# A change to a kernel

A Trainium2 kernel in Tile for eight cores. Each change is traced through the code before it is run; then its result is given, and at the end why.

## The inputs

From the reference program:

~~~python
kernel_name = 'mk_adaln_d1_jaxref_r8_7c14a1'
~~~

The reference program's inputs, by name, type and shape, before any split over the cores:

~~~text
L0_attn_x: bfloat16 [8, 512, 128]
L0_attn_A: bfloat16 [64, 64]
L0_attn_Bw: bfloat16 [64, 128]
L0_attn_Bb: bfloat16 [64]
L0_attn_Cw: bfloat16 [128, 64]
L0_attn_Cb: bfloat16 [128]
L0_attn_Dw: bfloat16 [128, 128]
L0_attn_Db: bfloat16 [128]
L0_attn_W_ih: bfloat16 [384, 128]
L0_attn_b_ih: bfloat16 [384]
L0_attn_W_hh: bfloat16 [384, 128]
L0_attn_b_hh: bfloat16 [384]
L0_attn_proj_w: bfloat16 [128, 128]
L0_attn_proj_b: bfloat16 [128]
L0_attn_gate_w: bfloat16 [2, 128]
L0_attn_gate_b: bfloat16 [2]
L0_ffn_gate_w: bfloat16 [8, 128]
L0_ffn_w1: bfloat16 [8, 128, 512]
L0_ffn_b1: bfloat16 [8, 512]
L0_ffn_w2: bfloat16 [8, 512, 128]
L0_ffn_b2: bfloat16 [8, 128]
L0_c: bfloat16 [8, 128]
L0_wmod: bfloat16 [128, 768]
~~~

## The kernel

This version passes the check below.

~~~python
from contextlib import ExitStack
from concourse import mybir
import concourse.bass as bass
from concourse.masks import make_identity
F32 = mybir.dt.float32
BF = mybir.dt.bfloat16
F16 = mybir.dt.float16
I32 = mybir.dt.int32
AF = mybir.ActivationFunctionType
ALU = mybir.AluOpType
AX = mybir.AxisListType
ET = mybir.EngineType
CORES = ("core_a", "core_b", "hbm")
T = 512
D = 128
NG = 12
WU = 48
C = 8
NJ = 32
TOL_G = 2.0 ** -3.5
TOL_S = 2.0 ** -3
def input_shard_spec():
    return {"L0_attn_x": (CORES, None, None), "L0_c": (CORES, None)}
def kernel(tc, ins, outs):
    nc = tc.nc
    out = outs[0]
    g = lambda n: ins["L0_attn_" + n]
    te, ve, se, gp, sy = nc.tensor, nc.vector, nc.scalar, nc.gpsimd, nc.sync
    with ExitStack() as ctx:
        cp = ctx.enter_context(tc.tile_pool(name="const", bufs=1))
        wk = ctx.enter_context(tc.tile_pool(name="work", bufs=2))
        pp = ctx.enter_context(tc.tile_pool(name="psum", bufs=1, space=bass.MemoryType.PSUM))
        def bank(tag, shape, dt=F32):
            return pp.tile(shape, dt, name=tag, tag=tag)
        def toks(i, off=0):
            lo = off + 256 * (i // 2) + i % 2
            return slice(lo, lo + 255, 2)
        def load(eng, name, shape, src):
            t = cp.tile(shape, BF, name=name)
            dst = t[:].rearrange("p (a b) d -> p a (b d)", b=2) if name == "x" else t[:]
            eng.dma_start(out=dst, in_=src)
            return t
        order = tc.manual_schedule(engines={ET.PE, ET.Activation, ET.DVE, ET.Pool})
        order.__enter__()
        zer = cp.tile([128, 4, 128], F16, name="zer")
        ve.memset(zer[:], 0.0)
        eps = cp.tile([128, 1], F32, name="eps")
        ve.memset(eps[:], 1e-5)
        x = load(sy, "x", [128, 4, D], ins["L0_attn_x"][0].rearrange("(a p b) d -> p a b d", p=128, b=2).rearrange("p a b d -> p a (b d)"))
        wmod = load(gp, "wmod", [128, 768], ins["L0_wmod"][:, :])
        wih = load(se, "wih", [128, 3, D], g("W_ih")[:, :].rearrange("(c p) d -> p c d", p=128))
        ccol = load(sy, "ccol", [128, 1], ins["L0_c"][0].unsqueeze(1))
        se.preload_act_table_set("natural_log_exp_and_others")
        whh = load(se, "whh", [128, 3, D], g("W_hh")[:, :].rearrange("(c p) d -> p c d", p=128))
        bih = load(sy, "bih", [1, 384], g("b_ih")[:].unsqueeze(0))
        bhh = load(sy, "bhh", [1, 384], g("b_hh")[:].unsqueeze(0))
        sBw = load(sy, "sBw", [64, D], g("Bw")[:, :])
        sA = load(sy, "sA", [64, 2, 64], g("A")[:, :].unsqueeze(1).to_broadcast([64, 2, 64]))
        bbr = load(sy, "bbr", [1, 2, 64], g("Bb")[:].unsqueeze(0).unsqueeze(0).to_broadcast([1, 2, 64]))
        idb = cp.tile([128, 128], BF, name="idb")
        make_identity(nc, idb[:])
        sDw = load(sy, "sDw", [128, D], g("Dw")[:, :])
        sPw = load(sy, "sPw", [128, D], g("proj_w")[:, :])
        sCw = load(sy, "sCw", [128, 2, 64], g("Cw")[:, :].unsqueeze(1).to_broadcast([128, 2, 64]))
        sgw = load(sy, "sgw", [2, D], g("gate_w")[:, :])
        cbr = load(sy, "cbr", [128, 1], g("Cb")[:].unsqueeze(1))
        dbr = load(sy, "dbr", [128, 1], g("Db")[:].unsqueeze(1))
        pbr = load(sy, "pbr", [128, 1], g("proj_b")[:].unsqueeze(1))
        gbr = load(sy, "gbr", [1, 2], g("gate_b")[:].unsqueeze(0))
        fgw = load(sy, "fgw", [8, D], ins["L0_ffn_gate_w"][:, :])
        b1r = load(sy, "b1r", [32, D], ins["L0_ffn_b1"][:, :].rearrange("e (c p) -> (e c) p", p=128))
        b2r = load(sy, "b2r", [8, D], ins["L0_ffn_b2"][:, :])
        w2 = load(sy, "w2", [128, 32, D], ins["L0_ffn_w2"][:, :, :].rearrange("e (c p) h -> p (e c) h", p=128))
        w1 = load(sy, "w1", [128, 8, 512], ins["L0_ffn_w1"][:, :, :].rearrange("e h f -> h e f"))
        ones = cp.tile([1, D], BF, name="ones")
        gp.memset(ones[:], 1.0)
        half = cp.tile([1, 1], BF, name="half")
        gp.memset(half[:], 0.5)
        idh = cp.tile([128, 128], F16, name="idh")
        gp.tensor_copy(idh[:], idb[:])
        atb = cp.tile([128, 128], BF, name="atb")
        gp.memset(atb[:], 0.0)
        bxp = cp.tile([128, WU + 256], F16, name="bxp")
        G = [cp.tile([128, T + 2], F16, name=f"G{i}") for i in range(2)]
        for t_ in G:
            gp.memset(t_[:, 0:2], 0.0)
        GL = G[(NG - 1) % 2]
        INJ = cp.tile([128, 4, 4, 128], F16, name="INJ")
        nw = cp.tile([128, 192], F16, name="nw")
        idf = cp.tile([128, 128], F32, name="idf")
        w8 = cp.tile([128, 8], F32, name="w8")
        oneb = cp.tile([128, 1], BF, name="oneb")
        nid = nw[:, 64:192]
        gp.memset(nw[:], 0.0)
        gp.tensor_scalar(nid, idh[:], -1.0, None, ALU.mult)
        gp.tensor_copy(idf[:], idb[:])
        gp.memset(oneb[:], 1.0)
        zt = [[cp.tile([128, 130], F16, name=f"z{j}_{q}") for q in range(2)] for j in range(4)]
        hT = cp.tile([128, T], F16, name="hT")
        wihT = cp.tile([128, 3, D], BF, name="wihT")
        whhT = cp.tile([128, 3, D], BF, name="whhT")
        bwT = cp.tile([128, 64], BF, name="bwT")
        oW = cp.tile([128, 3, D], F16, name="oW")
        cwT, dwT, pwT = oW[:, 0, :], oW[:, 1, :], oW[:, 2, :]
        gwT = cp.tile([128, 2], BF, name="gwT")
        fb_ = cp.tile([128, 40], F32, name="fb_")
        fgT, b1T = fb_[:, 0:8], fb_[:, 8:40]
        modc = cp.tile([128, 6], F32, name="modc")
        bcol = cp.tile([128, 7], F32, name="bcol")
        gcol = cp.tile([128, 2], F32, name="gcol")
        sgn = cp.tile([128, 2], F32, name="sgn")
        dg = cp.tile([128, 2, D], F16, name="dg")
        gbB = cp.tile([128, D], F32, name="gbB")
        on = cp.tile([128, 128], F16, name="on")
        gp.memset(on[:], 1.0)
        gx = cp.tile([128, 4, 2], F32, name="gx")
        ybr = cp.tile([1, 2, D], F16, name="ybr")
        w2g = cp.tile([128, 32, D], BF, name="w2g")
        b2g = cp.tile([8, D], F16, name="b2g")
        S = cp.tile([128, 256], F16, name="S")
        Sw = cp.tile([128, NJ], F16, name="Sw")
        Shi = cp.tile([128, 256], BF, name="Shi")
        Slo = cp.tile([128, 256], BF, name="Slo")
        st = cp.tile([128, 4, 6], F32, name="st")
        mv = cp.tile([128, 4, 2], F32, name="mv")
        sd = cp.tile([128, 4], F32, name="sd")
        rs = cp.tile([128, 4], F32, name="rs")
        xn = cp.tile([128, 4, D], F16, name="xn")
        csb = cp.tile([128, 1], F16, name="csb")
        cc_ = cp.tile([128, 3], F32, name="cc_")
        def keep_clock(n, tag="X3"):
            warm = bank(tag, [128, 512])
            for _ in range(n):
                te.matmul(warm[:], zer[:, 0, :], zer[:].rearrange("p a b -> p (a b)"), start=True, stop=True)
        keep_clock(6)
        wtp = bank("ZA", [128, 3, D], BF)
        for k in range(3):
            te.transpose(wtp[:, k, :], wih[:, k, :], idb[:])
        keep_clock(1)
        wtq = bank("s0", [128, 3, D], BF)
        for k in range(3):
            te.transpose(wtq[:, k, :], whh[:, k, :], idb[:])
        keep_clock(1)
        for i in range(4):
            ve.bn_stats(st[:, i, :], x[:, i, :])
        ve.tensor_scalar(cc_[:, 0:1], ccol[:], -80.0, None, ALU.max)
        for i in range(4):
            ve.bn_aggr(mv[:, i, :], st[:, i, :])
        se.activation(cc_[:, 1:2], cc_[:, 0:1], AF.Exp, scale=-1.0)
        se.activation(sd[:], mv[:, :, 1], AF.Ln, bias=eps[:])
        ve.tensor_copy(wihT[:, 0:2, :], wtp[:, 0:2, :])
        ve.tensor_scalar(cc_[:, 1:2], cc_[:, 1:2], 1.0, None, ALU.add)
        ve.tensor_copy(wihT[:, 2, :], wtp[:, 2, :])
        ve.reciprocal(cc_[:, 2:3], cc_[:, 1:2])
        ve.tensor_scalar(csb[:], ccol[:], cc_[:, 2:3], None, ALU.mult)
        se.activation(rs[:], sd[:], AF.Exp, scale=-0.5)
        se.preload_act_table_set("silu_and_others")
        mcp = bank("X0", [128, 16])
        for k, j in enumerate((1, 4, 0, 3, 2, 5)):
            te.matmul(mcp[:, k:k + 1], wmod[:, j * D:(j + 1) * D], csb[:, 0:1], start=True, stop=True)
        xtp = [bank(z_, [128, 256], F16) for z_ in ("ZB", "ZA")]
        for i in (3, 0, 1, 2):
            (gp if i == 3 else ve).tensor_scalar(xn[:, i, :], x[:, i, :], mv[:, i, 0:1], rs[:, i:i + 1], ALU.subtract, ALU.mult)
        for i in (0, 1, 2, 3):
            te.transpose(xtp[i // 2][:, i % 2 * D:(i % 2 + 1) * D], xn[:, i, :], idh[:])
        ve.tensor_scalar(modc[:, 0:2], mcp[:, 0:2], 1.0, None, ALU.add)
        ve.tensor_copy(modc[:, 2:6], mcp[:, 2:6])
        for j in range(4):
            for q in range(2):
                gp.memset(zt[j][q][:, 0:2], 0.0)
        for e in range(8):
            gp.memset(w8[:, e:e + 1], float(8 - e))
        mcq = bank("X1", [128, 16])
        one_, hf_ = ones[:, 0:1], half[:, 0:1]
        col = lambda row, q: row[:, q * D:(q + 1) * D]
        for k, (rows, wt) in enumerate((
                ((col(bih, 0), col(bhh, 0)), one_), ((col(bih, 1), col(bhh, 1)), one_), ((col(bih, 2),), one_),
                ((col(bhh, 2),), hf_), ((bbr[:].rearrange("o a b -> o (a b)"),), one_),
                ((col(bih, 0), col(bhh, 0)), hf_), ((col(bih, 1), col(bhh, 1)), hf_))):
            for m, row in enumerate(rows):
                te.matmul(mcq[:, k:k + 1], row, wt, start=m == 0, stop=m == len(rows) - 1)
        stp = bank("s1", [128, 128], BF)
        te.transpose(stp[:, 64:128], sBw[:], idb[0:64, 0:64])
        te.transpose(stp[:, 0:64], sA[:].rearrange("m a k -> m (a k)"), idb[0:64, 0:64])
        keep_clock(1)
        ile = lambda ap: ap.rearrange("d (q p) -> d p q", q=2)
        two = lambda ap: ap.rearrange("d (p q) -> d p q", q=2)
        ve.tensor_scalar(two(hT[:, 0:256]), ile(xtp[0][:]), modc[:, 0:1], modc[:, 2:3], ALU.mult, ALU.add)
        se.activation(two(hT[:, 256:512]), ile(xtp[1][:]), AF.Identity, bias=modc[:, 2:3], scale=modc[:, 0:1])
        se.copy(whhT[:, 0:2, :], wtq[:, 0:2, :])
        se.copy(bcol[:], mcq[:, 0:7])
        ve.tensor_copy(bwT[:], stp[:, 64:128])
        ve.tensor_copy(atb[0:64, 0:64], stp[0:64, 0:64])
        ve.tensor_copy(atb[64:128, 64:128], stp[64:128, 0:64])
        ve.tensor_scalar(whhT[:, 2, :], wtq[:, 2, :], 0.5, None, ALU.mult)
        for j in range(3):
            gp.tensor_copy(INJ[:, j, 0, :], bcol[:, 3:4].to_broadcast([128, 128]))
        state = [None]
        step_no = [-WU]
        live = {}
        last = []
        def ssm_pe():
            s = step_no[0]
            if s >= C:
                return
            if "ssm" not in live:
                live["ssm"] = bank("s1", [128, 2, NJ])
            p = live["ssm"][:, s % 2, :]
            i0 = WU + s
            te.matmul(p, idh[:], bxp[:, i0:i0 + 8 * (NJ - 1) + 1:8], start=True, stop=state[0] is None)
            if state[0] is not None:
                te.matmul(p, atb[:], state[0], start=False, stop=True)
            live["p"] = p
        def ssm_act():
            s = step_no[0]
            if s >= C:
                return
            step_no[0] += 1
            if s >= 0:
                o = S[:, s:s + 8 * (NJ - 1) + 1:8]
            elif s == -1:
                o = Sw[:]
            else:
                o = wk.tile([128, NJ], F16, name="ss")[:]
            last.append(se.activation(o, live["p"], AF.Silu))
            state[0] = o
        first = cp.tile([128, 2, 4, 128], F16, name="first")
        X = {}
        Z = [bank(z_, [128, 4, 128]) for z_ in ("ZA", "ZB")]
        U = {}
        NU = 4 * NG
        def unit(u):
            if u not in U:
                j = u % 4
                U[u] = {q: wk.tile([128, 128], F16, name=f"{q}{j}")[:] for q in ("tr", "tz", "zc", "pm", "nn")}
                U[u]["z"] = zt[j][(u // 4) % 2]
                if u < 4:
                    U[u]["tr"], U[u]["tz"] = first[:, 0, u, :], first[:, 1, u, :]
            return U[u]
        def zr(u, q):
            return Z[(u + 1 + q) % 2][:, 2 * ((u % 4) // 2) + q, :]
        def pe_inj(u):
            if 4 <= u < NU:
                if u % 4 not in X:
                    X[u % 4] = bank(f"X{u % 4}", [128, 2, 128])
                te.matmul(X[u % 4][:], idh[:], INJ[:, u % 4, 0:2, :], start=True, stop=False, skip_group_check=True)
        def keep_warm(u, n):
            for _ in range(n):
                te.matmul(X[u % 4][:], zer[:, 0, :], zer[:, 0:2, :], start=False, stop=False, skip_group_check=True)
        def pe_w(u):
            if 4 <= u < NU:
                k, j = u // 4, u % 4
                hp = G[(k - 1) % 2][:, 128 * j + 1:128 * j + 129]
                te.matmul(X[j][:, 1, :], whhT[:, 0, :], hp, start=False, stop=False, skip_group_check=True)
                te.matmul(X[j][:, 0, :], whhT[:, 2, :], hp, start=False, stop=True, skip_group_check=True)
        def pe_wz(u):
            if 4 <= u < NU:
                k, j = u // 4, u % 4
                hp = G[(k - 1) % 2][:, 128 * j + 1:128 * j + 129]
                te.matmul(zr(u, 0), idh[:], INJ[:, j, 2, :], start=True, stop=False, skip_group_check=True)
                te.matmul(zr(u, 0), whhT[:, 1, :], hp, start=False, stop=True, skip_group_check=True)
        def act_r(u):
            if 4 <= u < NU:
                j, t_ = u % 4, unit(u)
                se.activation(t_["tr"], X[j][:, 1, :], AF.Tanh, scale=0.5)
        def act_z(u):
            if 4 <= u < NU:
                j, t_ = u % 4, unit(u)
                se.activation(t_["tz"], zr(u, 0), AF.Tanh, scale=0.5)
        def pool_zc(u):
            if 0 <= u < NU:
                gp.tensor_scalar(unit(u)["zc"], unit(u)["tz"], -0.5, 0.5, ALU.mult, ALU.add)
        def pool_zz(u):
            if 0 <= u < NU:
                gp.tensor_scalar(unit(u)["z"][:, 2:130], unit(u)["tz"], 0.5, 0.5, ALU.mult, ALU.add)
        def dve_pm(u):
            if 4 <= u < NU:
                j, t_ = u % 4, unit(u)
                ve.scalar_tensor_tensor(t_["pm"], t_["tr"], 1.0, X[j][:, 0, :], ALU.add, ALU.mult)
            elif u < 4:
                ve.tensor_scalar(unit(u)["pm"], unit(u)["tr"], 1.0, bcol[:, 3:4], ALU.add, ALU.mult)
        def pe_injn(u):
            if 0 <= u < NU:
                te.matmul(zr(u, 1), idh[:], INJ[:, u % 4, 3, :], start=True, stop=False, skip_group_check=True)
        def pe_pm(u):
            if 0 <= u < NU:
                te.matmul(zr(u, 1), idh[:], unit(u)["pm"], start=False, stop=True, skip_group_check=True)
        def act_n(u):
            if 0 <= u < NU:
                last.append(se.activation(unit(u)["nn"], zr(u, 1), AF.Tanh))
        def dve_b(u):
            if 0 <= u:
                t_, lo = unit(u), 128 * (u % 4)
                ve.tensor_tensor(G[(u // 4) % 2][:, lo + 2:lo + 130], t_["zc"], t_["nn"], ALU.mult)
        def dve_scan(u):
            if 0 <= u:
                g_ = G[(u // 4) % 2][:, 128 * (u % 4) + 1:128 * (u % 4) + 130]
                ve.tensor_tensor_scan(g_, unit(u)["z"][:, 1:130], g_, 0.0, ALU.mult, ALU.add)
        flag = cp.tile([1, 1], I32, name="flag")
        def okays():
            ve.tensor_scalar(okb[:], okt[:], 1.0, None, ALU.is_le)
        def decide():
            tot = bank("X1", [128, 2 * D])
            for q in range(3):
                live["tot"] = te.matmul(tot[0:1, 0:1], okb[:, q:q + 1], oneb[:], start=q == 0, stop=q == 2)
            last.append(se.copy(flag[:], tot[0:1, 0:1]))
            te.matmul(tot[:, D:], on[:], dg[:, 1, :], start=True, stop=True)
            se.copy(gbB[:], tot[:, D:])
            gp.tensor_tensor(b2g[:], b2r[:], gbB[0:8, :], ALU.mult)
        extra = {}
        def later(n, f):
            extra.setdefault(n, []).append(f)
        gt = cp.tile([128, 4, 2], F32, name="gt")
        def prep(n):
            if n == 5:
                ve.tensor_scalar(dg[:, 0, :], idh[:], gcol[:, 0:1], None, ALU.mult)
            elif n == 6:
                ve.tensor_scalar(dg[:, 1, :], idh[:], gcol[:, 1:2], None, ALU.mult)
            elif n in (8, 10, 12):
                q = (n - 8) // 2
                if q == 0:
                    live["tw"] = bank("s0", [128, 512])
                w = (sCw[:].rearrange("f a s -> f (a s)"), sDw[:], sPw[:])[q]
                te.matmul(live["tw"][:, q * D:(q + 1) * D], w, dg[:, 0, :], start=True, stop=True)
            elif n == 14:
                tw = live["tw"]
                te.matmul(tw[:, 384:386], sgw[:], idb[0:2, 0:2], start=True, stop=True)
                te.matmul(tw[:, 386:394], fgw[:], idb[0:8, 0:8], start=True, stop=True)
                te.matmul(tw[:, 394:426], b1r[:], idb[0:32, 0:32], start=True, stop=True)
            elif n == 15:
                ve.tensor_copy(gwT[:], live["tw"][:, 384:386])
            elif n in (16, 17, 18):
                q = n - 16
                se.copy(oW[:, q, :], live["tw"][:, q * D:(q + 1) * D])
            elif n == 19:
                ve.tensor_copy(fb_[:], live["tw"][:, 386:426])
            elif n == 21:
                p = live["gp"] = bank("s0", [128, 512])
                gl = p[:, 0:8].rearrange("p (i k) -> p i k", i=4)
                te.matmul(gl, ones[:], gbr[:].unsqueeze(1).to_broadcast([1, 4, 2]), start=True, stop=False, skip_group_check=True)
                for i in range(4):
                    te.matmul(gl[:, i, :], hT[:, toks(i)], gwT[:], start=False, stop=True, skip_group_check=True)
            elif n == 22:
                p = live["gp"]
                te.matmul(p[0:1, 128:256], cbr[:], dg[:, 0, :], start=True, stop=False, skip_group_check=True)
                te.matmul(p[0:1, 128:256], dbr[:], dg[:, 0, :], start=False, stop=True, skip_group_check=True)
                te.matmul(p[0:1, 256:384], pbr[:], dg[:, 0, :], start=True, stop=True, skip_group_check=True)
            elif n == 24:
                se.activation(gt[:], live["gp"][:, 0:8].rearrange("p (i k) -> p i k", i=4), AF.Tanh, scale=0.5)
            elif n == 25:
                ve.tensor_scalar(gx[:], gt[:], 0.5, 0.5, ALU.mult, ALU.add)
                se.copy(ybr[:], live["gp"][0:1, 128:384].rearrange("p (a d) -> p a d", a=2))
            elif 29 <= n < 34:
                y0_part(n - 29)
        def after(later_, earlier):
            for e_ in earlier:
                tc.add_manual_dep(later_.ins, e_.ins.name, mybir.DependencyInfo(
                    mybir.DependencyClass.NoSync, mybir.DependencyReason.DATA), reason="table order")
        okt = cp.tile([128, 3], F32, name="okt")
        okb = cp.tile([128, 3], BF, name="okb")
        junk = cp.tile([128, 256], F16, name="junk")
        def seams():
            dsp = bank("s1", [128, NJ])
            te.matmul(dsp[:], idh[:], Sw[:], start=True, stop=False, skip_group_check=True)
            te.matmul(dsp[:, 1:NJ], nid, S[:, 7:8 * (NJ - 1):8], start=False, stop=False, skip_group_check=True)
            te.matmul(dsp[:, 0:1], nw[:, 0:128], S[:, 255:256], start=False, stop=True, skip_group_check=True)
            se.activation(junk[:, 0:NJ], dsp[:], AF.Square, scale=1.0 / TOL_S, accum_out=okt[:, 2:3])
        def change(h):
            a_, b_ = G[(NG - 2) % 2], G[(NG - 1) % 2]
            p = live.setdefault("chg", None) or bank("X0", [128, T])
            live["chg"] = p
            sl = slice(2 + 256 * h, 258 + 256 * h)
            te.matmul(p[:, 256 * h:256 * h + 256], idh[:], a_[:, sl], start=True, stop=False, skip_group_check=True)
            te.matmul(p[:, 256 * h:256 * h + 256], nid, b_[:, sl], start=False, stop=True, skip_group_check=True)
        def measure(h):
            se.activation(junk[:], live["chg"][:, 256 * h:256 * h + 256], AF.Square, scale=1.0 / TOL_G, accum_out=okt[:, h:h + 1])
        x1 = cp.tile([128, 4, D], F32, name="x1")
        t1s = cp.tile([128, 4, D], F32, name="t1s")
        def y0_part(k):
            if k == 0:
                live["y"] = bank("s0", [128, 4, D])
                te.matmul(live["y"][:], ones[:], ybr[:, 0:1, :].to_broadcast([1, 4, D]), start=True, stop=False, skip_group_check=True)
            else:
                te.matmul(live["y"][:, k - 1, :], hT[:, toks(k - 1)], dwT, start=False, stop=False, skip_group_check=True)
        def y1_half(hf, parts):
            rows = slice(64 * hf, 64 * hf + 64)
            for q in range(2):
                for p_ in parts:
                    te.matmul(live["y"][:, 2 * hf + q, :], p_[rows, q:256:2], oW[rows, 0, :], start=False, stop=p_ is parts[-1], skip_group_check=True)
        def y1_scale(i):
            ys = wk.tile([128, D], F32, name="ys")
            se.mul(ys[:], live["y"][:, i, :], gx[:, i, 0:1])
            live["t1s"] = gp.tensor_tensor(t1s[:, i, :], ys[:], x[:, i, :], ALU.add)
        def y1_add(i):
            ve.scalar_tensor_tensor(t1s[:, i, :], live["y"][:, i, :], gx[:, i, 0:1], x[:, i, :], ALU.mult, ALU.add)
        def idle(n):
            if "idle" not in live:
                live["idle"] = bank("X2", [128, T])
            for _ in range(n):
                te.matmul(live["idle"][:], zer[:, 0, :], zer[:].rearrange("p a b -> p (a b)"), start=True, stop=True)
        def y2_bias():
            y2 = bank("s1", [128, 4, D])
            b = te.matmul(y2[:], ones[:], ybr[:, 1:2, :].to_broadcast([1, 4, D]), start=True, stop=False, skip_group_check=True)
            return y2
        def sp():
            if "sp" not in live and step_no[0] < C:
                live["sp"] = True
                ssm_pe()
        def sa():
            if live.pop("sp", None):
                ssm_act()
        gin = {k: bank(b_, [128, 2, 256]) for k, b_ in enumerate(("X2", "X3", "X0"))}
        def gate_in(k, h):
            te.matmul(gin[k][:, h, :], wihT[:, k, :], hT[:, 256 * h:256 * h + 256], start=True, stop=True)
        def first_gate(q, h):
            se.activation(first[:, q, 2 * h:2 * h + 2, :], gin[q][:, h, :].rearrange("p (s t) -> p s t", s=2),
                          AF.Tanh, scale=0.5, bias=bcol[:, 5 + q:6 + q])
        def inj_n(h):
            ve.tensor_scalar(INJ[:, 2 * h:2 * h + 2, 3, :], gin[2][:, h, :].rearrange("p (s t) -> p s t", s=2),
                             bcol[:, 2:3], None, ALU.add)
        def inj_rz(q, h):
            se.activation(INJ[:, 2 * h:2 * h + 2, 1 + q, :], gin[q][:, h, :].rearrange("p (s t) -> p s t", s=2),
                          AF.Identity, bias=bcol[:, q:q + 1])
        bp = bank("s0", [128, WU + 256])
        gate_in(0, 0)
        gate_in(2, 0)
        gate_in(1, 0)
        first_gate(0, 0)
        inj_n(0)
        first_gate(1, 0)
        keep_clock(1, "s1")
        gate_in(0, 1)
        gate_in(2, 1)
        pe_injn(0)
        pe_injn(1)
        dve_pm(0)
        dve_pm(1)
        pe_pm(0)
        pe_pm(1)
        gate_in(1, 1)
        ve.tensor_scalar(unit(0)["zc"], unit(0)["tz"], -0.5, 0.5, ALU.mult, ALU.add)
        inj_n(1)
        pool_zz(0)
        pool_zc(1)
        pool_zz(1)
        mg = modc[:, 4:6]
        gp.tensor_scalar(sgn[:], mg, 0.0, 2.0, ALU.is_ge, ALU.mult)
        gp.tensor_scalar(sgn[:], sgn[:], -1.0, None, ALU.add)
        gp.tensor_tensor(gcol[:], mg, sgn[:], ALU.mult)
        gp.tensor_scalar(gcol[:], gcol[:], 0.25, None, ALU.max)
        gp.tensor_tensor(gcol[:], gcol[:], sgn[:], ALU.mult)
        gp.tensor_copy(INJ[:, 3, 0, :], bcol[:, 3:4].to_broadcast([128, 128]))
        te.matmul(bp[:], bbr[:].rearrange("o a b -> o (a b)"), one_.to_broadcast([1, WU + 256]), start=True, stop=False, skip_group_check=True)
        te.matmul(bp[0:64, WU:], bwT[:], hT[:, 0:256], start=False, stop=True, skip_group_check=True)
        te.matmul(bp[64:128, :], bwT[:], hT[:, 256 - WU:512], start=False, stop=True, skip_group_check=True)
        te.matmul(bp[0:64, 0:WU], zer[:, 0, 0:64], zer[:, 0, 0:WU], start=True, stop=True, skip_group_check=True)
        keep_clock(1, "s1")
        first_gate(0, 1)
        act_n(0)
        act_n(1)
        first_gate(1, 1)
        inj_rz(0, 0)
        slot = [(act_r, 3), (pe_wz, 3), (pe_injn, 2), (dve_b, 0), (dve_pm, 2), (pool_zz, 2), (pe_pm, 2), (pe_inj, 4),
                (dve_scan, 0), (pool_zc, 2), (act_z, 3), (act_n, 2), (pe_w, 4)]
        steps_at = {0: [sp], 4: [sa], 10: [sp], 14: [sa], 21: [sp], 25: [sa], 31: [sp], 35: [sa]}
        for n in range(NU):
            if n == NU - 3:
                okays()
            if n < 4:
                two_ = n % 3 == 2
                if two_:
                    sp()
                    sa()
                if n != 1:
                    act_r(n + 3)
                    pe_wz(n + 3)
                if n > 1:
                    pe_injn(n + 2)
                if not two_ and n > 1:
                    sp()
                dve_b(n)
                if n <= 1:
                    pe_injn(n + 2)
                if n == 2:
                    dve_scan(n)
                dve_pm(n + 2)
                if not two_:
                    sa()
                pe_pm(n + 2)
                if n == 1:
                    act_r(4)
                    act_n(3)
                    se.copy(bxp[:], bp[:])
                    pe_wz(4)
                if n >= 2:
                    pe_inj(n + 4)
                prep(n)
                if n != 2:
                    dve_scan(n)
                pool_zc(n + 2)
                act_z(n + 3)
                pool_zz(n + 2)
                if two_:
                    sp()
                    sa()
                if n != 1:
                    act_n(n + 2)
                if n == 0:
                    inj_rz(1, 0)
                if n == 1:
                    inj_rz(0, 1)
                if n == 2:
                    inj_rz(1, 1)
                if n < 2:
                    pe_inj(n + 4)
                if 0 < n < 4:
                    keep_warm(n + 4, 1)
                pe_w(n + 4)
            else:
                for q, (f, ahead) in enumerate(slot + [(None, 0)]):
                    for h in steps_at.get(n % 3 * (len(slot) + 1) + q, ()):
                        h()
                    if f:
                        f(n + ahead)
                    if f is pe_inj:
                        prep(n)
            if n == NU - 3:
                decide()
            if n in (NU - 7, NU - 5):
                change((n - (NU - 7)) // 2)
            if step_no[0] == C and "sp" not in live:
                step_no[0] += 1
                seams()
                y1_half(0, [S])
                live["end"] = [lambda: y1_scale(0), lambda: y1_scale(1), lambda: y1_half(1, [S])]
            elif live.get("end"):
                live["end"].pop(0)()
            if n in (NU - 6, NU - 4):
                measure((n - (NU - 6)) // 2)
            if n >= NU - 2:
                y1_add(n - (NU - 4))
            if n == NU - 1:
                y2 = y2_bias()
                idle(3)
        assert step_no[0] > C
        order.__exit__(None, None, None)
        xn2 = cp.tile([128, 4, D], F32, name="xn2")
        h2f = cp.tile([128, T], F32, name="h2f")
        h2b = cp.tile([128, T], BF, name="h2b")
        selw = cp.tile([128, 4, 8], F32, name="selw")
        sel16 = cp.tile([128, 4, 8], F16, name="sel16")
        acc = cp.tile([128, 4, D], F32, name="acc")
        mine = cp.tile([128, 4, D], BF, name="mine")
        every = [cp.tile([128, 8, 256], BF, name=f"every{q}") for q in range(2)]
        s2 = cp.tile([128, 4, 6], F32, name="s2")
        m2 = cp.tile([128, 4, 2], F32, name="m2")
        d2 = cp.tile([128, 4], F32, name="d2")
        r2 = cp.tile([128, 4], F32, name="r2")
        rot = [0]
        def ubank(shape, dt=F32):
            rot[0] += 1
            return bank(("X0", "X1", "X2", "s0", "s1", "X3")[rot[0] % 6], shape, dt)
        def fuse():
            mark = se.copy(junk[0:1, 0:1], GL[0:1, T + 1:T + 2])
            table = se.preload_act_table_set("natural_log_exp_and_others")
            after(table, [mark])
            for i in range(4):
                te.matmul(y2[:, i, :], GL[:, toks(i, 2)], pwT, start=False, stop=True, skip_group_check=True)
            warm = bank("X3", [128, T])
            for _ in range(6):
                te.matmul(warm[:], zer[:, 0, :], zer[:].rearrange("p a b -> p (a b)"), start=True, stop=True)
            return table
        h2p = []
        def skip(i):
            ve.scalar_tensor_tensor(x1[:, i, :], y2[:, i, :], gx[:, i, 1:2], t1s[:, i, :], ALU.mult, ALU.add)
        def stats(hf, table):
            hh = slice(2 * hf, 2 * hf + 2)
            for i in (2 * hf, 2 * hf + 1):
                ve.bn_stats(s2[:, i, :], x1[:, i, :])
            for i in (2 * hf, 2 * hf + 1):
                ve.bn_aggr(m2[:, i, :], s2[:, i, :])
            ln = se.activation(d2[:, hh], m2[:, hh, 1], AF.Ln, bias=eps[:])
            after(ln, [table])
            se.activation(r2[:, hh], d2[:, hh], AF.Exp, scale=-0.5)
        def normed(hf):
            h2p.append(bank(("ZA", "ZB")[hf], [128, 256]))
            for q in range(2):
                i = 2 * hf + q
                ve.tensor_scalar(xn2[:, i, :], x1[:, i, :], m2[:, i, 0:1], r2[:, i:i + 1], ALU.subtract, ALU.mult)
                te.transpose(h2p[hf][:, q * D:(q + 1) * D], xn2[:, i, :], idf[:])
            modulate(hf, h2b)
        def modulate(hf, dst):
            se.activation(dst[:, hf * 256:hf * 256 + 256], h2p[hf][:], AF.Identity, bias=modc[:, 3:4], scale=modc[:, 1:2])
        def gating():
            t8 = lambda nm: cp.tile([128, 4, 8], F32, name=nm)
            t1_ = lambda nm: cp.tile([128, 4], F32, name=nm)
            bc = lambda v: v[:].unsqueeze(2).to_broadcast([128, 4, 8])
            lp = ubank([128, 4, 8])
            for i in range(4):
                te.matmul(lp[:, i, :], h2f[:, i * D:(i + 1) * D], fgT, start=True, stop=True)
            mx, sm, ew, em = (t1_(q) for q in ("mx", "sm", "ew", "em"))
            dl, ex, eq, oh = (t8(q) for q in ("dl", "ex", "eq", "oh"))
            ve.tensor_reduce(mx[:], lp[:], AX.X, ALU.max)
            ve.tensor_tensor(dl[:], lp[:], bc(mx), ALU.subtract)
            se.activation(ex[:], dl[:], AF.Exp)
            ve.scalar_tensor_tensor(eq[:], dl[:], 0.0, w8[:].unsqueeze(1).to_broadcast([128, 4, 8]), ALU.is_ge, ALU.mult)
            ve.tensor_reduce(em[:], eq[:], AX.X, ALU.max)
            ve.tensor_tensor(oh[:], eq[:], bc(em), ALU.is_equal)
            ve.tensor_reduce(sm[:], ex[:], AX.X, ALU.add)
            ve.reciprocal(ew[:], sm[:])
            ve.tensor_tensor(selw[:], oh[:], bc(ew), ALU.mult)
            ve.tensor_copy(sel16[:], selw[:])
        swT = cp.tile([8, T], F16, name="swT")
        def bias_2():
            swp = ubank([8, T], F16)
            for i in range(4):
                te.transpose(swp[:, i * D:(i + 1) * D], sel16[:, i, :], idh[:])
            se.copy(swT[:], swp[:])
        def bias_2b():
            b2p = ubank([128, 4, D])
            for i in range(4):
                te.matmul(b2p[:, i, :], swT[:, i * D:(i + 1) * D], b2g[:], start=True, stop=True)
            ve.tensor_tensor(acc[:], b2p[:], acc[:], ALU.add)
        def up(e, i0, ni, on_dve):
            hid = wk.tile([128, 4, D * ni], BF, name=f"hid{ni}", bufs=2)
            for c in range(4):
                u = ubank([128, D * ni])
                te.matmul(u[:], w1[:, e, c * D:(c + 1) * D], h2b[:, i0 * D:(i0 + ni) * D], start=True, stop=True)
                col = b1T[:, 4 * e + c:4 * e + c + 1]
                if c in on_dve:
                    ve.tensor_scalar(hid[:, c, :], u[:], col, 0.0, ALU.add, ALU.max)
                else:
                    se.activation(hid[:, c, :], u[:], AF.Relu, bias=col)
            return e, i0, ni, hid
        flip = [0]
        def down(e, i0, ni, hid):
            flip[0] ^= 1
            o = bank(("ZA", "ZB")[flip[0]], [128, ni, D])
            for q in range(ni):
                for c in range(4):
                    te.matmul(o[:, q, :], hid[:, c, q * D:(q + 1) * D], w2g[:, 4 * e + c, :], start=c == 0, stop=c == 3)
            return e, i0, ni, o
        def add(e, i0, ni, o):
            dst = mine if e == 7 else acc
            src = x1 if e == 0 else acc
            for q in range(ni):
                i = i0 + q
                ve.scalar_tensor_tensor(dst[:, i, :], o[:, q, :], selw[:, i, e:e + 1], src[:, i, :], ALU.mult, ALU.add)
        def send(hf):
            with tc.collective(replica_groups=[list(range(8))], shared_outs=[every[hf][:]], sems=1) as cc:
                (recv,) = cc.sems
                cc.remote_dma_broadcast_einops(every[hf][:], mine[:, 2 * hf:2 * hf + 2, :].rearrange("p n d -> p (n d)"),
                                               remote_sem=recv, repeat="R p f -> S p R f")
                cc.wait_inc(recv, 16, acquire=[every[hf][:]])
            sy.dma_start(out=out[:, hf * 256:hf * 256 + 256, :].rearrange("r (p n) d -> p r (n d)", p=128),
                         in_=every[hf][:])
        fr = nc.values_load(flag[0:1, 0:1], min_val=0, max_val=384)
        with tc.If(fr < 384):
            fb = cp
            bxf = fb.tile([64, T], F32, name="bxf")
            pb = bank("s0", [64, T])
            te.matmul(pb[:], bwT[:], hT[:], start=True, stop=True)
            ve.tensor_scalar(bxf[:], pb[:], bcol[0:64, 4:5], None, ALU.add)
            atf = fb.tile([64, 64], F32, name="atf")
            ve.tensor_copy(atf[:], atb[0:64, 0:64])
            wf = fb.tile([128, 3, D], F32, name="wf")
            ve.tensor_copy(wf[:], whhT[:])
            IC = fb.tile([128, 4, T], F16, name="IC")
            for q in range(4):
                ve.tensor_copy(IC[:, q, :].rearrange("p (s t) -> p s t", s=4), INJ[:, :, q, :])
            hs = fb.tile([64, 1], F32, name="hs")
            ve.memset(hs[:], 0.0)
            hr = fb.tile([128, 1], F32, name="hr")
            ve.memset(hr[:], 0.0)
            Sf = fb.tile([64, T], F32, name="Sf")
            with tc.For_i(0, T) as t:
                at = bass.ds(t, 1)
                cin = fb.tile([128, 4], F32, name="cin")
                ve.tensor_copy(cin[:], IC[:, :, at].rearrange("p a o -> p (a o)"))
                bx1 = fb.tile([64, 1], F32, name="bx1")
                ve.tensor_copy(bx1[:], bxf[:, at])
                pu = bank("X1", [64, 1])
                te.matmul(pu[:], atf[:], hs[:], start=True, stop=True)
                pg = bank("ZA", [128, 4])
                for k in range(3):
                    te.matmul(pg[:, k:k + 1], wf[:, k, :], hr[:], start=True, stop=True)
                se.activation(hs[:], pu[:], AF.Silu, bias=bx1[:])
                ve.tensor_copy(Sf[:, at], hs[:])
                pre = fb.tile([128, 3], F32, name="pre")
                ve.tensor_tensor(pre[:, 0:1], pg[:, 0:1], cin[:, 1:2], ALU.add)
                ve.tensor_tensor(pre[:, 1:2], pg[:, 1:2], cin[:, 2:3], ALU.add)
                ve.tensor_tensor(pre[:, 2:3], pg[:, 2:3], cin[:, 0:1], ALU.add)
                tg = fb.tile([128, 2], F32, name="tg")
                se.activation(tg[:], pre[:, 0:2], AF.Tanh, scale=0.5)
                nv = fb.tile([128, 1], F32, name="nv")
                ve.scalar_tensor_tensor(nv[:], tg[:, 0:1], 1.0, pre[:, 2:3], ALU.add, ALU.mult)
                nt = fb.tile([128, 1], F32, name="nt")
                se.activation(nt[:], nv[:], AF.Tanh, bias=cin[:, 3:4])
                zz = fb.tile([128, 1], F32, name="zz")
                ve.tensor_scalar(zz[:], tg[:, 1:2], 0.5, 0.5, ALU.mult, ALU.add)
                df = fb.tile([128, 1], F32, name="df")
                ve.tensor_tensor(df[:], hr[:], nt[:], ALU.subtract)
                ve.scalar_tensor_tensor(hr[:], df[:], zz[:], nt[:], ALU.mult, ALU.add)
                ve.tensor_copy(GL[:, bass.ds(t + 2, 1)], hr[:])
            fhi = fb.tile([64, T], BF, name="fhi")
            ve.tensor_copy(fhi[:], Sf[:])
            flo = fb.tile([64, T], BF, name="flo")
            ve.tensor_tensor(flo[:], Sf[:], fhi[:], ALU.subtract)
            for o, i_ in ((Shi, fhi), (Slo, flo)):
                ve.tensor_copy(o[0:64, :], i_[:, 0:256])
                sy.dma_start(out=o[64:128, :], in_=i_[:, 256:512])
            for k in range(5):
                y0_part(k)
            for i in range(4):
                if i % 2 == 0:
                    y1_half(i // 2, [Shi, Slo])
                (y1_scale if i < 2 else y1_add)(i)
        order = tc.manual_schedule(engines={ET.PE, ET.Activation, ET.DVE, ET.Pool})
        order.__enter__()
        table = fuse()
        skip(0)
        skip(1)
        stats(0, table)
        skip(2)
        skip(3)
        normed(0)
        stats(1, table)
        for e in range(8):
            after(gp.tensor_tensor(w2g[:, 4 * e:4 * e + 4, :], w2[:, 4 * e:4 * e + 4, :],
                                   gbB[:].unsqueeze(1).to_broadcast([128, 4, D]), ALU.mult), [live["t1s"]])
        steps = [(0, 0, 2, (1,)), (0, 2, 2, (1,))] + [(e, 0, 4, (2,)) for e in range(1, 6)] + [
            (6, 0, 2, (2,)), (7, 0, 2, (1, 3)), (6, 2, 2, (2,)), (7, 2, 2, (1, 3))]
        hids, outs_ = [], []
        for k, st_ in enumerate(steps):
            hids.append(up(*st_))
            if k == 0:
                normed(1)
                for hf in range(2):
                    modulate(hf, h2f)
                gating()
            if k >= 1:
                outs_.append(down(*hids[k - 1]))
                if k == 2:
                    bias_2()
                if k == 3:
                    bias_2b()
                add(*outs_[k - 1])
                if steps[k - 1][:2] == (7, 0):
                    order.__exit__(None, None, None)
                    send(0)
                    order = tc.manual_schedule(engines={ET.PE, ET.Activation, ET.DVE, ET.Pool})
                    order.__enter__()
        add(*down(*hids[-1]))
        order.__exit__(None, None, None)
        send(1)
~~~

## The check

Each version is built for the chip and then run in the instruction-level simulator with its race detector on. The run must end, and the outputs must be finite and agree with the reference within bounds. A version can fail by a data race, a semaphore race, a deadlock, NaN or inf, wrong values, a read of memory that it has not written, or a refusal by the build. The simulator fills memory that was never written with NaN and refuses most reads of bytes that still belong to an earlier tile. Tile gives a tile its slot at its first write; tiles of one tag take their slots in the order in which the code first writes them, while other ready work may be reordered; a deadlock over slots is found when the kernel is built.

## Change 1, to the kernel above

~~~diff
--- before.py
+++ after.py
@@ -298,15 +298,16 @@
                 ve.tensor_tensor_scan(g_, unit(u)["z"][:, 1:130], g_, 0.0, ALU.mult, ALU.add)
         flag = cp.tile([1, 1], I32, name="flag")
         def okays():
-            ve.tensor_scalar(okb[:], okt[:], 1.0, None, ALU.is_le)
+            gp.tensor_scalar(okb[:], okt[:], 1.0, None, ALU.is_le)
         def decide():
-            tot = bank("X1", [128, 2 * D])
+            tot = live["row"] = bank("X1", [128, 2 * D])
             for q in range(3):
                 live["tot"] = te.matmul(tot[0:1, 0:1], okb[:, q:q + 1], oneb[:], start=q == 0, stop=q == 2)
             last.append(se.copy(flag[:], tot[0:1, 0:1]))
+        def gate_row():
+            tot = live["row"]
             te.matmul(tot[:, D:], on[:], dg[:, 1, :], start=True, stop=True)
             se.copy(gbB[:], tot[:, D:])
-            gp.tensor_tensor(b2g[:], b2r[:], gbB[0:8, :], ALU.mult)
         extra = {}
         def later(n, f):
             extra.setdefault(n, []).append(f)
@@ -391,8 +392,6 @@
             ys = wk.tile([128, D], F32, name="ys")
             se.mul(ys[:], live["y"][:, i, :], gx[:, i, 0:1])
             live["t1s"] = gp.tensor_tensor(t1s[:, i, :], ys[:], x[:, i, :], ALU.add)
-        def y1_add(i):
-            ve.scalar_tensor_tensor(t1s[:, i, :], live["y"][:, i, :], gx[:, i, 0:1], x[:, i, :], ALU.mult, ALU.add)
         def idle(n):
             if "idle" not in live:
                 live["idle"] = bank("X2", [128, T])
@@ -464,8 +463,6 @@
                 (dve_scan, 0), (pool_zc, 2), (act_z, 3), (act_n, 2), (pe_w, 4)]
         steps_at = {0: [sp], 4: [sa], 10: [sp], 14: [sa], 21: [sp], 25: [sa], 31: [sp], 35: [sa]}
         for n in range(NU):
-            if n == NU - 3:
-                okays()
             if n < 4:
                 two_ = n % 3 == 2
                 if two_:
@@ -524,24 +521,29 @@
                         f(n + ahead)
                     if f is pe_inj:
                         prep(n)
-            if n == NU - 3:
-                decide()
-            if n in (NU - 7, NU - 5):
-                change((n - (NU - 7)) // 2)
+            if n == NU - 7:
+                change(0)
             if step_no[0] == C and "sp" not in live:
                 step_no[0] += 1
                 seams()
+            if n == NU - 6:
                 y1_half(0, [S])
-                live["end"] = [lambda: y1_scale(0), lambda: y1_scale(1), lambda: y1_half(1, [S])]
-            elif live.get("end"):
-                live["end"].pop(0)()
-            if n in (NU - 6, NU - 4):
-                measure((n - (NU - 6)) // 2)
-            if n >= NU - 2:
-                y1_add(n - (NU - 4))
-            if n == NU - 1:
+            if n == NU - 5:
+                change(1)
+                measure(0)
+            if n == NU - 4:
+                measure(1)
+                y1_scale(0)
+            if n == NU - 3:
+                okays()
+                y1_scale(1)
+                decide()
+                y1_half(1, [S])
+                y1_scale(2)
+                y1_scale(3)
                 y2 = y2_bias()
-                idle(3)
+                gate_row()
+                idle(1)
         assert step_no[0] > C
         order.__exit__(None, None, None)
         xn2 = cp.tile([128, 4, D], F32, name="xn2")
@@ -714,7 +716,7 @@
             for i in range(4):
                 if i % 2 == 0:
                     y1_half(i // 2, [Shi, Slo])
-                (y1_scale if i < 2 else y1_add)(i)
+                y1_scale(i)
         order = tc.manual_schedule(engines={ET.PE, ET.Activation, ET.DVE, ET.Pool})
         order.__enter__()
         table = fuse()
@@ -728,6 +730,7 @@
         for e in range(8):
             after(gp.tensor_tensor(w2g[:, 4 * e:4 * e + 4, :], w2[:, 4 * e:4 * e + 4, :],
                                    gbB[:].unsqueeze(1).to_broadcast([128, 4, D]), ALU.mult), [live["t1s"]])
+        gp.tensor_tensor(b2g[:], b2r[:], gbB[0:8, :], ALU.mult)
         steps = [(0, 0, 2, (1,)), (0, 2, 2, (1,))] + [(e, 0, 4, (2,)) for e in range(1, 6)] + [
             (6, 0, 2, (2,)), (7, 0, 2, (1, 3)), (6, 2, 2, (2,)), (7, 2, 2, (1, 3))]
         hids, outs_ = [], []
~~~

### Trace

1. The hunks in order.
 - `okays` moves from `ve` to `gp`; it reads `okt`, writes `okb`.
 - `decide` is split. `gate_row` takes the `dg[:, 1, :]` product and the `gbB` copy, in the same X1 tile, now kept as `live["row"]`; the `b2g` product leaves it.
 - `y1_add` is removed.
 - `okays` is no longer called at the head of unit n = NU-3.
 - The tail is rearranged: `change(0)` at NU-7, `y1_half(0, [S])` at NU-6, `change(1)` and `measure(0)` at NU-5, `measure(1)` and `y1_scale(0)` at NU-4, everything else at NU-3, with `idle(1)`. `seams` keeps its condition. Banks X0, X1, X2, s0, s1; buffers S, okt, t1s, ys.
 - The fallback uses `y1_scale` for all four blocks.
 - `b2g` is computed after the eight `w2g` products.

2. `gp.tensor_scalar(okb[:], okt[:], 1.0, None, ALU.is_le)`. Both operands are SBUF tiles, [128, 3], F32 in and BF out. The Trainium skill's PSUM page forbids PSUM operands on GpSimd; there are none here. Writers of `okt`: column 0 by `measure(0)`, column 1 by `measure(1)`, column 2 by `seams`. With NU = 48 the measures are at n = 43 and 44 and `okays` at n = 45. `seams` depends on the step count in step 5. The consumer `okb[:, q:q + 1]` comes after it in `decide`. Closed but for `seams`.

3. `change(0)` at n = 41 and `change(1)` at n = 43: do they match the old places? `n in (NU-7, NU-5)` gave 41 with half 0 and 43 with half 1, so yes. At n = 41, G[0] holds scans 40 and 41, and G[1] holds units 36 and 37 of the sweep before. `dve_b(44)`, the next writer of that half of G[1], is at n = 44. The chg tile takes X0, whose last reader is `dve_pm(44)` at n = 42. PE waits there; what `dve_pm(44)` needs (`pe_w(44)` at n = 40, `act_r(44)` at n = 41) is ahead of `change(0)`. DVE's preceding `dve_b(42)` needs `act_n(42)` at n = 40, which is ahead too. No cycle. `measure(0)` one unit later still reads its own half of the X0 tile.

4. What does `y1_half(0, [S])` read? With `rows = slice(0, 64)` it takes `p_[rows, q:256:2]` for q = 0 and 1, so all 256 columns of S on partitions 0-63. S is written only by `ssm_act`: `o = S[:, s:s + 8 * (NJ - 1) + 1:8]`. Step s fills columns s, s+8, ..., so all columns exist only after steps s = 0 to 7. In the old code the call sat under `step_no[0] == C`, which guaranteed it. The new guard is only `n == NU - 6`. Question: how many steps are done at n = 42?

5. Count the steps from `step_no = [-48]`.
 - n = 0 and n = 1: `two_` is false and `n > 1` is false, so no `sp`; their `sa` finds nothing.
 - n = 2: `two_` is true, sp/sa twice. Total 2.
 - n = 3: one sp and one sa. Total 3.
 - From n = 4, `len(slot) + 1` is 14, so position is n % 3 * 14 + q. Remainder 0 covers 0-13: sp at 0, sa at 4, sp at 10. Remainder 1 covers 14-27: sa at 14, sp at 21, sa at 25. Remainder 2 covers 28-41: sp at 31, sa at 35.
 - n = 4: the sa at 14 finds nothing, then one step. Total 4. n = 5: total 5.
 - n = 6: total 6 and one open sp. n = 7: total 8. n = 8: total 9. So four steps per three units, and total 5 + 4m after n = 5 + 3m.
 - m = 12: after n = 41 the total is 53, `step_no` = 5.
 - n = 42 (remainder 0): one step, s = 5, total 54; then `ssm_pe` for s = 6 is issued with its activation still to come.
 - n = 43 (remainder 1): activation of s = 6, then all of s = 7. Total 56, `step_no` = 8 = C.
 The total 56 = WU + C agrees with the constants, and `seams` first fires at n = 43. That is before `okays` at n = 45, which closes step 2.

6. So at the end of n = 42 the written columns of S are those with column mod 8 in 0..5. `y1_half(0, [S])` reads columns 6, 14, ..., 254 with q = 0 and columns 7, 15, ..., 255 with q = 1. Does anything else write them first? S is a `const` tile under its own tag, with no memset; its other mentions are `seams`, which only reads, and `state[0]`, an alias of written columns. Could the scheduler move the read later? Dependencies follow traced order: the matmul is traced before the s = 6 and s = 7 activations, so those become writes after a read. PE and ACT are also under `manual_schedule`. The read therefore precedes the write.

7. Effect: these columns are the stationary operand of matmuls into `live["y"][:, 0, :]` and `live["y"][:, 1, :]`. Never-written SBUF is NaN in the simulator, so a quarter of the output rows of both blocks become NaN (positions 3, 7, ... of each). `y1_scale(0)` and `y1_scale(1)` carry them into `t1s`, `skip` into `x1`, and on to the sent output. The flag from `okt` does not look at y, so the fallback is not triggered by it.

8. Remaining places. `y1_half(1, [S])` at n = 45 is after the count reaches 56: closed. The `ys` tiles rotate over two slots, each freed by its `gp` add, and no other engine's order blocks that add. `y2_bias` takes s1 after dsp, whose reader is in `seams`, n = 43. `idle` takes X2, last read by `dve_pm(46)` at n = 44.

9. `gate_row`'s `start=True` clears bits of the X1 bank, but the group at `tot[0:1, 0:1]` has finished its three matmuls, and clearing leaves data. `gbB` is written before the `w2g` and `b2g` products, and `b2g` is read first in `bias_2b`, traced at k = 3, after its new place. `live["t1s"]` is still set by `y1_scale`. All closed.

10. Weighing: the only fault is the early `y1_half(0, [S])`, and it is certain on every schedule. The cause is a read of unwritten columns within an otherwise written tile. Since the simulator supplies NaN for such bytes, the forecast is that it shows as NaN in the y product; reporting as an unwritten read is the nearest alternative.

Verdict before the run: it produces NaN or inf (chance of passing: 4 in 100).

### Result

The version read memory that it had not written, or went out of bounds.

~~~text
concourse.bass_interp.WorkerFailure: Worker process crashed during simulation: 1 (exit code 1), 2 (exit code 1), 3 (exit code 1), 4 (exit code 1), 5 (exit code 1), 6 (exit code 1), 7 (exit code 1), 8 (exit code 1)
Worker 1 raised RuntimeError: Attempt to read data for sbuf tensor S_210 (id: 70) accessed memory that's partially uninitialized
(The other workers' errors are in this exception's `raised`, and on stderr.)
~~~

## Why change 1 failed

Another version passed the same check. Against the failing version:

~~~diff
--- before.py
+++ after.py
@@ -526,12 +526,11 @@
             if step_no[0] == C and "sp" not in live:
                 step_no[0] += 1
                 seams()
-            if n == NU - 6:
-                y1_half(0, [S])
             if n == NU - 5:
                 change(1)
                 measure(0)
             if n == NU - 4:
+                y1_half(0, [S])
                 measure(1)
                 y1_scale(0)
             if n == NU - 3:
~~~

The message names the tensor `S_210` as "partially uninitialized"; the reader is `y1_half(0, [S])` under `if n == NU - 6:`, the only call that the passing version moves. With NU = 48 that is n = 42. `ssm_act` fills S one step at a time through `S[:, s:s + 8 * (NJ - 1) + 1:8]`. `step_no` starts at -48. The calls give 53 steps by the end of n = 41; n = 42 adds s = 5 and only opens s = 6 with `sp`. The activations for s = 6 and s = 7 run in n = 43. So at n = 42 the columns with remainder 6 or 7 modulo 8 are unwritten, while `p_[rows, q:256:2]` for q = 0 and 1 takes all 256 columns on partitions 0-63. No memset covers S.

The rule comes from the message and the stated check: a matmul's read of SBUF touching unwritten bytes is refused. In the passing kernel the call stood under `step_no[0] == C`, which protected it.

The repair deletes the `NU - 6` call and puts `y1_half(0, [S])` at `NU - 4`, n = 44, after both activations and before `y1_scale(0)`. That is a cure.

By the code's order a chip would multiply stale column contents and, unless the fallback ran, put wrong values into y (not run).

The trace in hindsight. The cause was right, but its appearance was not: steps 4 to 6 decided it, and their count recounts (53 steps after n = 41, 54 after n = 42, 56 after n = 43). Step 7, "a quarter of the output rows of both blocks become NaN", is false for this run: the simulator refused the read of S, so no NaN travelled. Step 10, "it shows as NaN in the y product", is false likewise; the refusal it ranked as "the nearest alternative" is what happened. The result settles that a matmul's read that covers unwritten columns of a partly written SBUF tile is refused at the read. It does not test steps 8 and 9 beyond that point; the version with `y1_half(0, [S])` moved passed with those lines.

To carry over. When a call guarded by a progress counter is moved to a fixed loop index, recount the counter at that index and compare the columns then written with the columns the call reads; a matmul's read that covers unwritten columns of a partly written tile is refused here.
